# Multi-head cross-attention with similarity-biased image-prompt attention, output projection and residual

A Trainium2 kernel in Tile, and a series of changes to it. Each change is traced through the code, then its result is given.

For eight batches and five head groups each, TensorE forms scores, ScalarE takes the exponentials with the negated row maximum as bias, and VectorE transposes the probabilities so that `multiplied` can contract them with the Gram matrix and the values in one pass. `finish` is a generator that normalises, builds the image-prompt softmax, projects through `wo_sb`, adds the residual and stores `out[b]`; `run` and `next` advance its pieces between later steps. The last batch has its own loop and tail, in which batch 6 and heads 0 to 15 of batch 7 use the `bd` branch of `finish`, and heads 16 to 19 use the late branch. PSUM comes from three pools: `ps_qd` with four banks, `ps_sc` and `ps_mm` with two each. Semaphores are derived from tile accesses, and listed engines keep the order of the code.

## The inputs

The reference program's inputs, by name, type and shape:

~~~text
x: float32 [8, 112, 320]
ctx_2048: float32 [8, 375, 512]
fside_S_0: float32 [112]
L0_xattn_W_q: float32 [320, 320]
L0_xattn_W_k: float32 [512, 320]
L0_xattn_W_v: float32 [512, 320]
L0_xattn_W_k_ip: float32 [512, 320]
L0_xattn_W_v_ip: float32 [512, 320]
L0_xattn_W_out: float32 [320, 320]
L0_xattn_b_out: float32 [320]
~~~

## The kernel

This version passes the check below.

~~~python
from contextlib import ExitStack
import concourse.bass as bass
import concourse.tile as tile
from concourse import mybir
from concourse.masks import make_identity
from concourse._compat import with_exitstack
F32 = mybir.dt.float32
AF = mybir.ActivationFunctionType
ALU = mybir.AluOpType
AX = mybir.AxisListType
HEADS = 20
NIP = 4
SEM_SCALE = 0.5
EPS = 1e-12
@with_exitstack
def kernel_body(
    ctx: ExitStack,
    tc: tile.TileContext,
    x: bass.AP,
    ehs: bass.AP,
    smask: bass.AP,
    w_q: bass.AP,
    w_k: bass.AP,
    w_v: bass.AP,
    w_k_ip: bass.AP,
    w_v_ip: bass.AP,
    w_out: bass.AP,
    b_out: bass.AP,
    out: bass.AP,
):
    nc = tc.nc
    P = 128
    B, S, C = x.shape
    T, E = ehs.shape[1:]
    H = HEADS
    D = C // H
    TT = T - NIP
    NT = (T + P - 1) // P
    TP = NT * P
    NE = E // P
    HC = P // D
    NC = (C + P - 1) // P
    CP = NC * P
    FULL = C // P
    REST = C - FULL * P
    RG = 32
    HN = H * NIP
    VW = NIP + 1 + D
    UW = TT + VW
    UV = UW - D
    SCALE = D ** -0.5
    N = B * NIP
    GROUP = 4
    NG = H // GROUP
    BLK = TP // RG
    QN = P // RG
    WC = [UW - c * P for c in range(NT)]
    GCOL = [sum(WC[:c]) for c in range(NT + 1)]
    GW = GCOL[NT]
    UCOL = QN * GW
    assert (H, D, NC, NT, P) == (20, 16, 3, 3, 128) and RG == 2 * D
    groups = [[i * HC + 2 * a + r for a in range(GROUP)] for i in range(2) for r in range(2)]
    groups.append([2 * HC + a for a in range(GROUP)])
    const = ctx.enter_context(tc.tile_pool(name="const", bufs=1))
    io = ctx.enter_context(tc.tile_pool(name="io", bufs=2))
    work = ctx.enter_context(tc.tile_pool(name="work", bufs=2))
    small = ctx.enter_context(tc.tile_pool(name="small", bufs=3))
    dram = ctx.enter_context(tc.tile_pool(name="dram", bufs=2, space=bass.MemoryType.DRAM))
    ps_qd = ctx.enter_context(tc.tile_pool(name="ps_qd", bufs=4, space=bass.MemoryType.PSUM))
    ps_sc = ctx.enter_context(tc.tile_pool(name="ps_sc", bufs=2, space=bass.MemoryType.PSUM))
    ps_mm = ctx.enter_context(tc.tile_pool(name="ps_mm", bufs=2, space=bass.MemoryType.PSUM))
    def bank(name, spare=False):
        if spare:
            return ps_sc.tile([P, 512], F32, tag="sc", name=name)
        return ps_mm.tile([P, 512], F32, tag="mm", name=name)
    engines = {mybir.EngineType.PE, mybir.EngineType.SP, mybir.EngineType.DVE}
    ctx.enter_context(tc.manual_schedule(engines=engines))
    prologue = ctx.enter_context(ExitStack())
    prologue.enter_context(tc.manual_schedule())
    x_sb = const.tile([S, B, C], F32, tag="x_sb", name="x_sb")
    wq_sb = const.tile([P, NC, CP], F32, tag="wq_sb", name="wq_sb")
    wk_sb = const.tile([P, NE, CP], F32, tag="wk_sb", name="wk_sb")
    wv_sb = const.tile([P, NE, C + REST], F32, tag="wv_sb", name="wv_sb")
    wip = work.tile([P, UCOL], F32, tag="u", name="wip")
    wkip_sb = wip[:, : NE * CP].rearrange("p (e f) -> p e f", f=CP)
    wvip_sb = wip[:, NE * CP : NE * (CP + C)].rearrange("p (e f) -> p e f", f=C)
    wo_sb = const.tile([P, NC, C], F32, tag="wo_sb", name="wo_sb")
    ip_sb = const.tile([N, E], F32, tag="ip_sb", name="ip_sb")
    sm_sb = const.tile([S, 1], F32, tag="sm_sb", name="sm_sb")
    bias_sb = const.tile([S, C], F32, tag="bias_sb", name="bias_sb")
    def load_channels(eng, t, w):
        eng.dma_start(t[:, :FULL, :C], w[: FULL * P, :].rearrange("(i p) f -> p i f", p=P))
        eng.dma_start(t[:REST, FULL, :C], w[FULL * P :, :])
    def load_embed(eng, t, w):
        eng.dma_start(t[:, :, :C], w.rearrange("(e p) f -> p e f", p=P))
    def spread(eng, t):
        v = t[:, :, FULL * P :].rearrange("p k (a r d) -> p k a r d", r=2, d=D)
        for a in (3, 2, 1):
            eng.tensor_copy(v[:, :, a, 0, :], v[:, :, a // 2, a % 2, :])
        eng.memset(v[:, :, :, 1, :], 0.0)
    def load_ctx(b):
        ct = io.tile([P, NT, E], F32, tag="ct", name=f"ct_{b}")
        for c in range(NT):
            rows = min(P, T - c * P)
            some = rows - rows % 16
            nc.sync.dma_start(ct[:some, c, :], ehs[b, c * P : c * P + some, :])
            if some < rows:
                nc.sync.dma_start(ct[some:rows, c, :], ehs[b, c * P + some : c * P + rows, :])
        return ct
    loaded = {0: load_ctx(0)}
    nc.scalar.dma_start(ip_sb, ehs[:, TT:, :])
    wv_in = work.tile([P, BLK, P], F32, tag="xgT", name="wv_in")
    wv_in = wv_in.rearrange("p j k -> p (j k)")[:, : NE * C].rearrange("p (e f) -> p e f", f=C)
    load_embed(nc.sync, wv_in, w_v)
    nc.sync.dma_start(x_sb[:, 0, :], x[0])
    load_channels(nc.sync, wq_sb, w_q)
    load_embed(nc.sync, wk_sb, w_k)
    loaded[1] = load_ctx(1)
    ident = const.tile([P, P], F32, tag="ident", name="ident")
    make_identity(nc, ident)
    nc.gpsimd.memset(wq_sb[REST:, FULL, :], 0.0)
    half = const.tile([P, P], F32, tag="half", name="half")
    nc.gpsimd.memset(half, 1.0)
    for q in range(QN):
        nc.gpsimd.memset(half[q * RG : (q + 1) * RG, q * RG : (q + 1) * RG], 0.5)
    hmask = const.tile([P, HC], F32, tag="hmask", name="hmask")
    nc.vector.tensor_reduce(
        hmask, ident.rearrange("p (h d) -> p h d", d=D), AX.X, ALU.add
    )
    nc.vector.tensor_scalar_mul(hmask, hmask, SCALE)
    emask = const.tile([P, 2], F32, tag="emask", name="emask")
    nc.vector.tensor_reduce(
        emask, hmask.rearrange("p (g r) -> p r g", r=2), AX.X, ALU.add
    )
    ug = const.tile([P, GCOL[NT]], F32, tag="ug", name="ug")
    for c in range(NT):
        nc.gpsimd.memset(ug[:, GCOL[c + 1] - D - 1 : GCOL[c + 1] - D], 1.0)
        nc.gpsimd.memset(ug[:, GCOL[c + 1] - D : GCOL[c + 1]], 0.0)
    NX = 2
    x_ring = []
    for i in range(NX):
        xt = const.tile([P, QN, TP], F32, tag=f"xg_{i}", name=f"xg_{i}")
        nc.gpsimd.memset(xt, 0.0)
        x_ring.append(xt)
    attn_ring = []
    for i in range(2):
        attn_ring.append(const.tile([S, CP], F32, tag=f"attn_{i}", name=f"attn_{i}"))
    k3 = const.tile([P, NT, GROUP, 2, D], F32, tag="k3", name="k3")
    def more_constants():
        nc.gpsimd.memset(k3[:, :, :, 1, :], 0.0)
        nc.gpsimd.memset(wo_sb[REST:, FULL, :], 0.0)
        for at in attn_ring:
            nc.gpsimd.memset(at[:, C:], 0.0)
    ipT = const.tile([P, NE, N], F32, tag="ipT", name="ipT")
    ipnT = const.tile([P, NE, N], F32, tag="ipnT", name="ipnT")
    kipb = const.tile([P, NC, B, HC, NIP], F32, tag="kipb", name="kipb")
    vipd = dram.tile([N, C], F32, tag="vipd", name="vipd", bufs=1)
    vipx = dram.tile([2, H, NIP, C], F32, tag="vipx", name="vipx", bufs=1)
    def order_values():
        wv_by = wv_sb[:, :, :C].rearrange("p e (a g d) -> p e a g d", g=NG, d=D)
        for i in range(FULL):
            nc.vector.tensor_copy(
                wv_by[:, :, :, 2 * i : 2 * i + 2, :],
                wv_in[:, :, i * P : (i + 1) * P].rearrange("p e (a r d) -> p e a r d", r=2, d=D),
            )
        nc.vector.tensor_copy(
            wv_by[:, :, :, 2 * FULL, :],
            wv_in[:, :, FULL * P :].rearrange("p e (a d) -> p e a d", d=D),
        )
    def normalised_prompts():
        sq = work.tile([N, E], F32, tag="ipn", name="ipsq", bufs=1)
        ss = small.tile([N, 1], F32, tag="ipss", name="ipss", bufs=1)
        nc.vector.tensor_tensor_reduce(
            out=sq, in0=ip_sb, in1=ip_sb, scale=1.0, scalar=0.0, op0=ALU.mult, op1=ALU.add,
            accum_out=ss,
        )
        nc.vector.tensor_scalar_max(ss, ss, EPS * EPS)
        rn = small.tile([N, 1], F32, tag="iprn", name="iprn", bufs=1)
        nc.scalar.activation(rn, ss, AF.Sqrt)
        nc.vector.reciprocal(rn, rn)
        ipn = work.tile([N, E], F32, tag="ipn", name="ipn", bufs=1)
        nc.vector.tensor_scalar(ipn, ip_sb, rn, 0.5, op0=ALU.mult, op1=ALU.mult)
        yield
        for src, dst, n in ((ipn, ipnT, "n"), (ip_sb, ipT, "r")):
            ps = bank(f"ps_ipT{n}")
            for e in range(NE):
                nc.tensor.transpose(
                    ps[:, e * N : (e + 1) * N], src[:, e * P : (e + 1) * P], ident[:N, :N]
                )
            nc.vector.tensor_copy(
                dst, ps[:, : NE * N].rearrange("p (e n) -> p e n", n=N)
            )
        yield
    def prompt_projections():
        spread(nc.gpsimd, wkip_sb)
        for i in range(NC):
            ps = bank(f"ps_kip{i}")
            for e in range(NE):
                nc.tensor.matmul(
                    ps[:, :N],
                    wkip_sb[:, e, i * P : (i + 1) * P],
                    ipT[:, e, :],
                    start=(e == 0),
                    stop=(e == NE - 1),
                )
            kip = work.tile([P, N], F32, tag="kip", name=f"kip_{i}")
            nc.scalar.copy(kip, ps[:, :N])
            nc.vector.tensor_tensor(
                kipb[:, i],
                kip.rearrange("p (b n) -> p b n", n=NIP).unsqueeze(2).to_broadcast([P, B, HC, NIP]),
                hmask.unsqueeze(1).unsqueeze(3).to_broadcast([P, B, HC, NIP]),
                ALU.mult,
            )
            yield
        ps = bank("ps_vip")
        for e in range(NE):
            nc.tensor.matmul(
                ps[:N, :C], ipT[:, e, :], wvip_sb[:, e, :], start=(e == 0), stop=(e == NE - 1)
            )
        vip = work.tile([N, C], F32, tag="vip", name="vip", bufs=1)
        nc.scalar.copy(vip, ps[:N, :C])
        yield
        nc.sync.dma_start(vipd, vip)
        yield
    queries = {}
    pairs = [[0]] + [list(range(b, min(b + 2, B))) for b in range(1, B, 2)]
    def project_queries(bs):
        n = len(bs)
        xT = work.tile([P, NC, 2 * S], F32, tag="xT", name=f"xT_{bs[0]}", bufs=1)
        qT = work.tile([P, NC, 2 * S], F32, tag="qT", name=f"qT_{bs[0]}", bufs=2)
        qm = work.tile([P, NC, 2, 2 * S], F32, tag="qm", name=f"qm_{bs[0]}", bufs=2)
        for j, b in enumerate(bs):
            queries[b] = (qT, qm, j)
        nc.gpsimd.memset(xT[REST:, FULL, :], 0.0)
        for i in range(NC):
            cn = min(P, C - i * P)
            if bs[0] == 0:
                ps = ps_qd.tile([P, 512], F32, tag="qd", name=f"ps_x_0_{i}")
            else:
                ps = bank(f"ps_x_{bs[0]}_{i}", spare=bs[0] > 1 and i > 0)
            for j, b in enumerate(bs):
                nc.tensor.transpose(
                    ps[:cn, j * S : (j + 1) * S], x_sb[:, b, i * P : i * P + cn], ident[:S, :S]
                )
            nc.scalar.copy(xT[:cn, i, : n * S], ps[:cn, : n * S])
            yield
        for i in range(NC):
            ps = bank(f"ps_q_{bs[0]}_{i}")
            for j in range(NC):
                nc.tensor.matmul(
                    ps[:, : n * S],
                    wq_sb[:, j, i * P : (i + 1) * P],
                    xT[:, j, : n * S],
                    start=(j == 0),
                    stop=(j == NC - 1),
                )
            for r in range(2 if i < FULL else 1):
                nc.vector.tensor_scalar_mul(
                    qm[:, i, r, : n * S], ps[:, : n * S], emask[:, r : r + 1]
                )
            nc.scalar.copy(qT[:, i, : n * S], ps[:, : n * S])
            yield
    st = {}
    def load_next(b):
        if 2 <= b < B:
            loaded[b] = load_ctx(b)
    def begin(b):
        s = st[b] = dict(ct=loaded.pop(b))
        s["ctxT"] = work.tile([P, NE, TP], F32, tag="ctxT", name=f"ctxT_{b}")
        nc.gpsimd.memset(s["ctxT"][:, :, T:], 0.0)
        s["kT"] = work.tile([P, NC, TT], F32, tag="kT", name=f"kT_{b}")
        s["vext"] = work.tile([P, NT, C + REST], F32, tag="vext", name=f"vext_{b}", bufs=1)
        s["k3"] = k3
        s["vd"] = dram.tile([TP, C], F32, tag="vd", name=f"vd_{b}")
        s["u"] = work.tile([P, UCOL], F32, tag="u", name=f"u_{b}")
        s["vr"] = work.tile([P, BLK, NG, D], F32, tag="vr", name=f"vr_{b}")
        s["ipl"] = work.tile([S, H, NIP], F32, tag="ipl", name=f"ipl_{b}")
        s["ss"] = work.tile([S, H], F32, tag="ss", name=f"ss_{b}")
        s["pvs"] = work.tile([S, H, VW], F32, tag="pvs", name=f"pvs_{b}")
        s["vip"] = work.tile([S, NIP, H, D], F32, tag="vipb", name=f"vip_{b}")
    def region(b, c):
        u = st[b]["u"].rearrange("p (q w) -> p q w", w=GW)
        return u[:, :, GCOL[c] : GCOL[c + 1]]
    def transposed_context(b):
        begin(b)
        s = st[b]
        ct, ctxT = s["ct"], s["ctxT"]
        for c in range(NT):
            rows = min(P, TT - c * P)
            ps = bank(f"ps_c_{b}_{c}", spare=b > 1 and c > 0)
            for e in range(NE):
                nc.tensor.transpose(
                    ps[:, e * P : e * P + rows],
                    ct[:rows, c, e * P : (e + 1) * P],
                    ident[:rows, :rows],
                )
            o = ctxT[:, :, c * P : c * P + rows]
            i = ps.rearrange("p (e t) -> p e t", t=P)[:, :, :rows]
            if c % 2 and b < 1:
                nc.vector.tensor_copy(o, i)
            else:
                nc.scalar.copy(o, i)
            yield
    def awake(n, end=False):
        if end:
            ps = ps_qd.tile([P, 512], F32, tag="qd", name=f"ps_w_{n}")
        else:
            ps = bank(f"ps_w_{n}", spare=True)
        for _ in range(n):
            nc.tensor.matmul(ps[:, :P], ident, ident, start=True, stop=True)
    def first_gram():
        ctxT = st[0]["ctxT"]
        banks = []
        for c in range(NT):
            banks.append(ps_qd.tile([P, 512], F32, tag="qd", name=f"ps_g_0_{c}"))
            if c == NT - 1:
                nc.gpsimd.tensor_copy(ctxT[:, :, TT:T], ipnT[:, :, :NIP])
            c0, c1 = c * P, min(c * P + P, T)
            for r in range(c + 1):
                for e in range(NE):
                    nc.tensor.matmul(
                        banks[r][:, c0 - r * P : c1 - r * P],
                        ctxT[:, e, r * P : (r + 1) * P],
                        ctxT[:, e, c0:c1],
                        start=(e == 0),
                        stop=(e == NE - 1),
                    )
                if c == NT - 1:
                    doubled(banks[r], r)
                yield
    def doubled(ps, c):
        t0 = c * P
        k = min(P, TT - t0)
        g = ug[:, GCOL[c] : GCOL[c] + T - t0]
        nc.scalar.mul(g, ps[:, : T - t0], 2.0)
        nc.gpsimd.tensor_tensor(g[:, :k], g[:, :k], half[:, :k], ALU.mult)
    def gram(b):
        ctxT = st[b]["ctxT"]
        nc.gpsimd.tensor_copy(ctxT[:, :, TT:T], ipnT[:, :, b * NIP : (b + 1) * NIP])
        for c in range(NT):
            t0 = c * P
            ps = bank(f"ps_g_{b}_{c}")
            for e in range(NE):
                nc.tensor.matmul(
                    ps[:, : T - t0],
                    ctxT[:, e, t0 : t0 + P],
                    ctxT[:, e, t0:T],
                    start=(e == 0),
                    stop=(e == NE - 1),
                )
            doubled(ps, c)
            yield
    def gram_to_groups(b, blocks):
        for q in blocks:
            for a in range(GROUP):
                nc.sync.dma_start(
                    st[b]["u"][a * RG : (a + 1) * RG, q * GW : (q + 1) * GW],
                    ug[q * RG : (q + 1) * RG, :],
                )
    def keys(b):
        s = st[b]
        for i in range(NC):
            ps = bank(f"ps_k_{b}_{i}")
            if b > 0 and i == FULL:
                for c in range(NT):
                    rows = min(P, TT - c * P)
                    nc.tensor.transpose(
                        ps[:, c * P : c * P + rows],
                        s["k3"][:rows, c].rearrange("p a r d -> p (a r d)"),
                        ident[:rows, :rows],
                    )
                nc.scalar.copy(s["kT"][:, i, :], ps[:, :TT])
                yield
                return
            for e in range(NE):
                nc.tensor.matmul(
                    ps[:, :TT],
                    wk_sb[:, e, i * P : (i + 1) * P],
                    s["ctxT"][:, e, :TT],
                    start=(e == 0),
                    stop=(e == NE - 1),
                )
            nc.scalar.copy(s["kT"][:, i, :], ps[:, :TT])
            yield
    def values(b):
        s = st[b]
        ctxT, vext = s["ctxT"], s["vext"]
        w = C + REST if b > 0 else C
        for c in range(NT):
            ps = bank(f"ps_v_{b}_{c}")
            for e in range(NE):
                nc.tensor.matmul(
                    ps[:, :w],
                    ctxT[:, e, c * P : (c + 1) * P],
                    wv_sb[:, e, :w],
                    start=(e == 0),
                    stop=(e == NE - 1),
                )
            nc.scalar.copy(vext[:, c, :w], ps[:, :w])
            if w > C and c == NT - 1:
                nc.gpsimd.tensor_copy(
                    s["k3"][:, :, :, 0, :],
                    vext[:, :, C:].rearrange("p c (a d) -> p c a d", d=D),
                )
            yield
    def values_to_dram(b, eng, c0=0, c1=NT):
        eng.dma_start(
            st[b]["vd"][c0 * P : c1 * P].rearrange("(c p) x -> p c x", p=P),
            st[b]["vext"][:, c0:c1, :C],
        )
    def values_to_groups(b):
        s = st[b]
        w = NG * D
        for a in range(GROUP):
            nc.sync.dma_start(
                s["vr"][a * RG : (a + 1) * RG].rearrange("p j g d -> p j (g d)"),
                s["vd"][:, a * w : (a + 1) * w].rearrange("(j i) x -> i j x", i=RG),
            )
    def prompt_values(b):
        nc.sync.dma_start(
            st[b]["vip"].rearrange("p n h d -> p (n h d)"),
            vipd[b * NIP : (b + 1) * NIP, :].rearrange("n c -> (n c)").partition_broadcast(S),
        )
    def prompt_values_by_head():
        nc.sync.dma_start(
            vipx,
            vipd[N - 2 * NIP :, :]
            .rearrange("(b n) c -> b n c", n=NIP)
            .unsqueeze(1)
            .to_broadcast([2, H, NIP, C]),
        )
    def load_prompt_values_by_head():
        bd = io.tile([P, NT, E], F32, tag="ct", name="bd")[:HN, :2, :CP]
        nc.sync.dma_start(bd[:, :, :C], vipx.rearrange("b h n c -> (h n) b c"))
        return bd
    def own_channels(bd):
        nc.gpsimd.memset(bd[:, :, C:], 0.0)
        v = bd[:, :, :C].rearrange("p b (h d) -> p b h d", d=D)
        for sign, base in ((1, 0), (-1, NIP - 1)):
            nc.gpsimd.affine_select(
                out=v,
                in_=v,
                compare_op=ALU.is_ge,
                fill=0.0,
                base=base,
                pattern=[[0, 2], [-sign * NIP, H], [0, D]],
                channel_multiplier=sign,
            )
    def placed(b, g):
        s = st[b]
        for c in range(NT):
            nc.gpsimd.tensor_copy(
                region(b, c)[:, :, UV - c * P :], s["vr"][:, c * QN : (c + 1) * QN, g, :]
            )
    def prompt_logits(b):
        s = st[b]
        qT, _, j = queries[b]
        ps = bank(f"ps_ip_{b}")
        for i in range(NC):
            heads = slice(0, HC, 1) if i < FULL else slice(0, HC, 2)
            hn = min(HC, H - i * HC)
            nc.tensor.matmul(
                ps[:S, i * HC * NIP : (i * HC + hn) * NIP],
                qT[:, i, j * S : (j + 1) * S],
                kipb[:, i, b, heads, :],
                start=True,
                stop=True,
            )
        nc.scalar.copy(s["ipl"], ps[:S, :HN].rearrange("p (h n) -> p h n", n=NIP))
        yield
    def scores(b, g, a, early=False, ps=None):
        s = st[b]
        _, qm, j = queries[b]
        i, r = g // 2, g % 2
        if early and (g + a // 2) % 2:
            ps = ps_qd.tile([P, 512], F32, tag="qd", name=f"ps_s_{b}_{g}_{a}")
        elif ps is None:
            ps = ps_sc.tile([P, 512], F32, tag="sc", name=f"ps_s_{b}_{g}_{a}")
        nc.tensor.matmul(
            ps[:S, :TT],
            qm[a * RG : (a + 1) * RG, i, r, j * S : (j + 1) * S],
            s["kT"][a * RG : (a + 1) * RG, i, :],
            start=True,
            stop=True,
        )
        s["sc", g, a] = ps
    def probabilities(b, g, a):
        s = st[b]
        ps = s.pop(("sc", g, a))
        nmx = small.tile([S, 1], F32, tag="nmx", name=f"nmx_{b}_{g}_{a}", bufs=4)
        nc.vector.tensor_reduce(nmx, ps[:S, :TT], AX.X, ALU.max, negate=True)
        if ("p", g) not in s:
            s["p", g] = work.tile([S, GROUP, TT], F32, tag="p", name=f"p_{b}_{g}", bufs=3)
        p = s["p", g][:, a, :]
        nc.scalar.activation(p, ps[:S, :TT], AF.Exp, bias=nmx)
        xg = x_ring[(b * NG + g) % NX]
        nc.sync.dma_start(
            xg[a * RG : a * RG + S // QN, :, :TT], p
        )
    def transposed(b, g):
        xg = x_ring[(b * NG + g) % NX]
        xT = work.tile([P, BLK, P], F32, tag="xgT", name=f"xgT_{b}_{g}")
        nc.vector.transpose(
            xT.rearrange("p j (k q) -> p q j k", q=QN),
            xg.rearrange("p q (j k) -> p q j k", k=RG),
        )
        st[b]["xT", g] = xT
    def multiplied(b, g):
        s = st[b]
        xT = s.pop(("xT", g))
        banks = []
        for a in range(GROUP):
            if b == B - 1 and (g, a // 2) in ((1, 0), (2, 1), (3, 1), (4, 1)):
                banks.append(bank(f"ps_qd_{b}_{g}_{a}", spare=g == 3))
            else:
                banks.append(ps_qd.tile([P, 512], F32, tag="qd", name=f"ps_qd_{b}_{g}_{a}"))
        for j in range(BLK):
            c, q = j // QN, j % QN
            for a in range(GROUP):
                nc.tensor.matmul(
                    banks[a][:S, j * RG : UW],
                    xT[a * RG : (a + 1) * RG, j, :S],
                    region(b, c)[a * RG : (a + 1) * RG, q, q * RG :],
                    start=(j == 0),
                    stop=(j == BLK - 1),
                )
            yield
        s["qd", g] = banks
    def value_sums(b, g, a0=0):
        s = st[b]
        for h, ps in list(zip(groups[g], s["qd", g]))[a0:]:
            nc.scalar.copy(s["pvs"][:, h, :], ps[:S, TT:UW])
    def shared(b, g):
        s = st[b]
        some = list(enumerate(zip(groups[g], s["qd", g])))[:2]
        t = work.tile([P, NE, TP], F32, tag="ctxT", name=f"shared_{b}_{g}")
        prods = [t[:S, a, :TT] for a, _ in some]
        p = s["p", g]
        for a, (h, ps) in some:
            if b == B - 1:
                nc.scalar.copy(s["pvs"][:, h, :], ps[:S, TT:UW])
            nc.scalar.copy(prods[a], ps[:S, :TT])
        yield
        for a, _ in some:
            nc.gpsimd.tensor_tensor(prods[a], prods[a], p[:, a, :], ALU.mult)
        yield
        for a, (h, _) in some:
            nc.scalar.activation(prods[a], prods[a], AF.Copy, accum_out=s["ss"][:, h : h + 1])
        yield
    def reduced(b, g, a0=0):
        s = st[b]
        for a, (h, ps) in list(enumerate(zip(groups[g], s.pop(("qd", g)))))[a0:]:
            junk = small.tile([S, TT], F32, tag="junk", name=f"junk_{b}_{h}", bufs=1)
            nc.vector.tensor_tensor_reduce(
                out=junk,
                in0=ps[:S, :TT],
                in1=s["p", g][:, a, :],
                scale=1.0,
                scalar=0.0,
                op0=ALU.mult,
                op1=ALU.add,
                accum_out=s["ss"][:, h : h + 1],
            )
        del s["p", g]
    def finish(b, heads=(0, H), eng=None, late=False, bd=None):
        s = st[b]
        eng = eng or nc.gpsimd
        h0, h1 = heads
        n = h1 - h0
        part = slice(h0, h1)
        def sm(name):
            return small.tile([S, H], F32, tag=name, name=f"{name}_{b}_{h0}", bufs=1)[:, :n]
        def sm4(name):
            return small.tile([S, H, NIP], F32, tag=name, name=f"{name}_{b}_{h0}", bufs=1)[:, :n]
        def over_ip(t):
            return t.unsqueeze(2).to_broadcast([S, n, NIP])
        pvs = s["pvs"][:, part]
        if not late:
            if b == B - 1:
                s["xb"] = work.tile([P, NE, TP], F32, tag="ctxT", name=f"xb_{b}")[:S, 0, :C]
            else:
                s["xb"] = work.tile([S, C], F32, tag="xb", name=f"xb_{b}", bufs=1)
            nc.gpsimd.tensor_tensor(s["xb"], x_sb[:, b, :], bias_sb, ALU.add)
        z = pvs[:, :, NIP]
        z2 = sm("z2")
        nc.vector.scalar_tensor_tensor(z2, z, EPS * EPS, z, ALU.mult, ALU.mult)
        rn = sm("rn")
        nc.vector.tensor_tensor(rn, s["ss"][:, part], z2, ALU.max)
        yield
        nc.scalar.activation(rn, rn, AF.Sqrt)
        nc.scalar.preload_act_table(AF.Exp)
        zr = sm("zr")
        nc.vector.reciprocal(zr, z)
        attn = attn_ring[b % 2]
        ah = attn[:, :C].rearrange("p (h d) -> p h d", d=D)[:, part]
        eng.tensor_tensor(
            ah, pvs[:, :, NIP + 1 :], zr.unsqueeze(2).to_broadcast([S, n, D]), ALU.mult
        )
        yield
        nc.vector.reciprocal(rn, rn)
        fu = sm4("fu")
        nc.vector.tensor_tensor(fu, pvs[:, :, :NIP], over_ip(rn), ALU.mult)
        nc.vector.scalar_tensor_tensor(fu, fu, SEM_SCALE, s["ipl"][:, part], ALU.mult, ALU.add)
        mx = sm("mx")
        nc.vector.tensor_reduce(mx, fu, AX.X, ALU.max)
        nc.vector.tensor_tensor(fu, fu, over_ip(mx), ALU.subtract)
        yield
        ex = sm4("ex")
        nc.scalar.activation(ex, fu, AF.Exp)
        yield
        sx = sm("sx")
        nc.vector.tensor_reduce(sx, ex, AX.X, ALU.add)
        rx = sm("rx")
        nc.vector.reciprocal(rx, sx)
        w = sm4("w")
        nc.vector.scalar_tensor_tensor(w, ex, sm_sb, over_ip(rx), ALU.mult, ALU.mult)
        yield
        i0, i1 = h0 * D // P, -(-h1 * D // P)
        if bd is not None:
            ps = ps_qd.tile([P, 512], F32, tag="qd", name=f"ps_wT_{b}")
            nc.tensor.transpose(
                ps[: n * NIP, :S], w.rearrange("s h n -> s (h n)"), ident[:S, :S]
            )
            wT = work.tile([P, NE, TP], F32, tag="ctxT", name=f"wT_{b}")[:, 0, :S]
            nc.scalar.copy(wT[: n * NIP], ps[: n * NIP, :S])
            yield
            ps = bank(f"ps_a_{b}_{h0}")
            for i in range(i0, i1):
                o = ps[:, i * S : (i + 1) * S]
                nc.tensor.matmul(
                    o, attn[:, i * P : (i + 1) * P], ident[:S, :S], start=True, stop=False
                )
                nc.tensor.matmul(
                    o,
                    bd[: n * NIP, i * P : (i + 1) * P],
                    wT[: n * NIP],
                    start=False,
                    stop=True,
                )
            aT = work.tile([P, NC, S], F32, tag="aT", name=f"aT_{b}_{h0}")
            nc.scalar.copy(
                aT[:, i0:i1], ps[:, i0 * S : i1 * S].rearrange("p (i s) -> p i s", s=S)
            )
            yield
            s["o"] = bank(f"ps_o_{b}", spare=True)
            for i in range(i0, i1):
                nc.tensor.matmul(
                    s["o"][:S, :C], aT[:, i, :], wo_sb[:, i, :], start=(i == 0), stop=(i == NC - 1)
                )
            if h1 < H:
                yield
                return
            yield
        else:
            yield from prompt_sums_and_projection(
                b, s, eng, part, n, h0, h1, i0, i1, w, attn, ah, late
            )
        ob = work.tile([S, C], F32, tag="ob", name=f"ob_{b}", bufs=1)
        nc.vector.tensor_tensor(ob, s["o"][:S, :C], s["xb"], ALU.add)
        yield
        nc.sync.dma_start(out[b], ob)
        del st[b]
        yield
    def prompt_sums_and_projection(b, s, eng, part, n, h0, h1, i0, i1, w, attn, ah, late):
        wv = work.tile([S, NIP, H, D], F32, tag="wv", name=f"wv_{b}_{h0}", bufs=1)[:, :, :n]
        eng.tensor_tensor(
            wv,
            s["vip"][:, :, part],
            w.rearrange("p h n -> p n h").unsqueeze(3).to_broadcast([S, NIP, n, D]),
            ALU.mult,
        )
        if late:
            ips = small.tile([S, GROUP, D], F32, tag="ips", name=f"ips_{b}", bufs=1)
            nc.vector.tensor_reduce(ips, wv.rearrange("p n h d -> p h d n"), AX.X, ALU.add)
            nc.vector.tensor_tensor(ah, ah, ips, ALU.add)
        else:
            eng.tensor_tensor(wv[:, :2], wv[:, :2], wv[:, 2:], ALU.add)
            eng.tensor_tensor(ah, ah, wv[:, 0], ALU.add)
            eng.tensor_tensor(ah, ah, wv[:, 1], ALU.add)
        yield
        ps = bank(f"ps_a_{b}_{h0}", spare=True)
        for i in range(i0, i1):
            nc.tensor.transpose(
                ps[:, i * S : (i + 1) * S], attn[:, i * P : (i + 1) * P], ident[:S, :S]
            )
        aT = work.tile([P, NC, S], F32, tag="aT", name=f"aT_{b}_{h0}")
        nc.scalar.copy(
            aT[:, i0:i1], ps[:, i0 * S : i1 * S].rearrange("p (i s) -> p i s", s=S)
        )
        yield
        if not late:
            s["o"] = bank(f"ps_o_{b}")
        ps = s["o"]
        for i in range(i0, i1):
            nc.tensor.matmul(
                ps[:S, :C], aT[:, i, :], wo_sb[:, i, :], start=(i == 0), stop=(i == NC - 1)
            )
        yield
    def drain(*gens):
        for gen in gens:
            for _ in gen:
                pass
    LEAD = 2
    steps = [(b, g) for b in range(B) for g in range(NG)]
    gens = {}
    def run(key, make, pieces=1):
        if key not in gens:
            gens[key] = make()
        for _ in range(pieces):
            next(gens[key], None)
    def between(b, g):
        nb = b + 1
        new = nb < B
        first = [bs for bs in pairs if bs[0] == (nb if b == 0 else nb + 1)]
        rest = [bs for bs in pairs if bs[0] == nb]
        if g == 0:
            if new:
                run(("g", nb), lambda: gram(nb), 3)
            if b == 0:
                run(("pp",), prompt_projections, NC + 1)
            if b > 0 and new:
                run(("f", b - 1), lambda: finish(b - 1))
        if g == 1:
            if new:
                run(("v", nb), lambda: values(nb), 2)
            for bs in first if b == 0 else ():
                run(("q", bs[0]), lambda: project_queries(bs), 3)
        if g == 2 and new:
            run(("v", nb), None)
            run(("k", nb), lambda: keys(nb))
            for bs in first if b == 0 else ():
                run(("q", bs[0]), None)
        if g == 2 and b > 0 and new:
            run(("f", b - 1), None, 2)
        if g == 3:
            if new:
                run(("k", nb), None, 1)
            for bs in first if b > 0 else ():
                run(("q", bs[0]), lambda: project_queries(bs), 3)
            if new:
                run(("t", b), lambda: prompt_logits(b))
            if new:
                run(("k", nb), None, 1)
            if b > 0 and new:
                run(("f", b - 1), None)
            for bs in rest:
                run(("q", bs[0]), None)
        if g == 4:
            if nb + 1 < B:
                run(("c", nb + 1), lambda: transposed_context(nb + 1))
            if b > 0 and new:
                run(("f", b - 1), None, 2)
            if nb + 1 < B:
                run(("c", nb + 1), None, 2)
            for bs in (first if b > 0 else []) + rest:
                run(("q", bs[0]), None)
            if nb == B - 1:
                run(("t", nb), lambda: prompt_logits(nb))
    prompts = normalised_prompts()
    context = transposed_context(0)
    products = first_gram()
    next(prompts)
    awake(4)
    next(context)
    awake(3)
    next(context)
    next(products)
    next(prompts)
    next(context)
    order_values()
    drain(products)
    gram_to_groups(0, range(QN))
    run(("v", 0), lambda: values(0))
    run(("q", 0), lambda: project_queries(pairs[0]), 3)
    run(("v", 0), None, 2)
    values_to_dram(0, nc.scalar)
    spread(nc.gpsimd, wq_sb)
    nc.gpsimd.tensor_copy(wv_sb[:, :, C:], wk_sb[:, :, FULL * P : C])
    spread(nc.gpsimd, wk_sb)
    run(("q", 0), None)
    run(("k", 0), lambda: keys(0))
    run(("q", 0), None)
    for a in range(GROUP):
        scores(0, 0, a, early=True)
        probabilities(0, 0, a)
    run(("q", 0), None)
    values_to_groups(0)
    for a in range(GROUP):
        scores(0, 1, a, early=True)
        probabilities(0, 1, a)
    load_embed(nc.sync, wkip_sb, w_k_ip)
    load_embed(nc.sync, wvip_sb, w_v_ip)
    nc.sync.dma_start(x_sb[:, 1:5, :], x[1:5].rearrange("b s c -> s b c"))
    load_channels(nc.sync, wo_sb, w_out)
    nc.sync.dma_start(sm_sb, smask.unsqueeze(1))
    nc.sync.dma_start(bias_sb, b_out.partition_broadcast(S))
    nc.sync.dma_start(x_sb[:, 5:, :], x[5:].rearrange("b s c -> s b c"))
    transposed(0, 0)
    placed(0, 0)
    run(("k", 0), None, 2)
    drain(transposed_context(1))
    more_constants()
    prologue.close()
    ctx.enter_context(tc.manual_schedule(engines=engines | {mybir.EngineType.Activation}))
    for n, (b, g) in enumerate(steps[:-NG]):
        coming = steps[n + LEAD]
        for j, _ in enumerate(multiplied(b, g)):
            for a in {0: (2, 3), 6: (0, 1)}.get(j, ()):
                scores(*coming, a)
                if j == 0:
                    probabilities(*coming, a)
            if j == 2:
                transposed(*steps[n + 1])
                if 1 <= g <= 3:
                    gram_to_groups(b + 1, {1: (0,), 2: (2,), 3: (3,)}[g])
                if g in (1, 2) and b > 0:
                    run(("f", b - 1), None)
        value_sums(b, g)
        if g == 2 and b > 0:
            run(("f", b - 1), None)
        for a in (0, 1):
            probabilities(*coming, a)
        if n == len(steps) - NG - 1:
            sums = shared(b, g)
            next(sums)
            reduced(b, g, 2)
        else:
            reduced(b, g)
        placed(*steps[n + 1])
        if g == 0 and b > 1:
            run(("f", b - 2), None)
        if g == 0:
            load_next(b + 2)
        elif g == 1:
            gram_to_groups(b + 1, (1,))
        elif g == 3:
            values_to_groups(b + 1)
        if g == 1 and b == 0:
            run(("pp",), None)
        if (b, g) == (B - 3, 1):
            prompt_values_by_head()
        if (b, g) == (B - 2, 1):
            bd = load_prompt_values_by_head()
        if g == NG - 1 and b < B - 2:
            prompt_values(b)
        between(b, g)
        if g == 1:
            values_to_dram(b + 1, nc.sync, 0, 2)
        if g == 2:
            values_to_dram(b + 1, nc.sync, 2)
    ctx.enter_context(
        tc.manual_schedule(
            engines=engines | {mybir.EngineType.Activation, mybir.EngineType.Pool}
        )
    )
    next(sums)
    b = B - 1
    before = ("f", b - 1)
    places = {0: {0: (2, 3), 1: (0, 1)}, 1: {0: (2, 3), 2: (0, 1)}, 2: {0: (2, 3), 2: (0, 1)}}
    for g in range(NG):
        own = {}
        for a in (0, 1) if g in places else ():
            if g == 0:
                own[a] = bank(f"ps_s_{b}_{g + LEAD}_{a}")
            elif g == 2:
                own[a] = ps_qd.tile([P, 512], F32, tag="qd", name=f"ps_s_{b}_{g + LEAD}_{a}")
        for j, _ in enumerate(multiplied(b, g)):
            for a in places.get(g, {}).get(j, ()):
                if g == 1 and a < 2:
                    own[a] = ps_qd.tile([P, 512], F32, tag="qd", name=f"ps_s_{b}_{g + LEAD}_{a}")
                scores(b, g + LEAD, a, ps=own.get(a))
                probabilities(b, g + LEAD, a)
            if j != 2:
                continue
            drain(sums)
            if g == 2:
                run(before, lambda: finish(b - 1, bd=bd[:, 0]))
            if g + 1 < NG:
                transposed(b, g + 1)
            if g == 3:
                run(before, None, 2)
                nc.scalar.preload_act_table(AF.Sqrt)
        if g <= LEAD:
            sums = shared(b, g)
            next(sums)
            value_sums(b, g, 2)
            reduced(b, g, 2)
        else:
            value_sums(b, g)
            if g == NG - 1:
                run(before, None)
                next(first)
                run(before, None)
                nc.scalar.preload_act_table(AF.Sqrt)
                run(before, None)
            reduced(b, g)
        if g + 1 < NG:
            placed(b, g + 1)
        if g <= LEAD:
            next(sums)
        if g == 0:
            run(("f", b - 2), None)
        if g == 1:
            prompt_values(b)
            own_channels(bd)
        if g == 2:
            run(before, None)
        if g == 3:
            first = finish(b, (0, FULL * HC), bd=bd[:, 1])
            next(first)
            next(first)
            run(before, None)
            next(first)
    last = finish(b, (FULL * HC, H), nc.vector, late=True)
    next(last)
    next(first)
    next(last)
    awake(3, end=True)
    next(first)
    for _ in range(2):
        next(last)
    for _ in range(2):
        next(first)
    for _ in range(4):
        next(last)
    drain(gens[before])
    drain(first)
    drain(last)
_INS = [
    "x",
    "ctx_2048",
    "fside_S_0",
    "L0_xattn_W_q",
    "L0_xattn_W_k",
    "L0_xattn_W_v",
    "L0_xattn_W_k_ip",
    "L0_xattn_W_v_ip",
    "L0_xattn_W_out",
    "L0_xattn_b_out",
]
_OUTS = [((8, 112, 320), "float32")]
def kernel(**inputs):
    import numpy as _np
    import concourse.bacc as _bacc
    import concourse.tile as _tile
    from concourse import mybir as _mybir
    from concourse.bass_utils import run_bass_kernel_spmd as _run
    nc = _bacc.Bacc("TRN2", target_bir_lowering=False, num_devices=1)
    arrays, args = {}, []
    for name in _INS:
        a = _np.ascontiguousarray(inputs[name])
        arrays[f"in_{name}_dram"] = a
        args.append(
            nc.dram_tensor(
                f"in_{name}_dram", a.shape, _mybir.dt.from_np(a.dtype), kind="ExternalInput"
            ).ap()
        )
    for i, (shape, dtype) in enumerate(_OUTS):
        dt = _mybir.dt.from_np(_np.dtype(dtype))
        args.append(nc.dram_tensor(f"out_{i}_dram", shape, dt, kind="ExternalOutput").ap())
    with _tile.TileContext(nc) as tc:
        kernel_body(tc, *args)
    r = _run(nc, [arrays], core_ids=[0])
    got = tuple(r.results[0][f"out_{i}_dram"] for i in range(len(_OUTS)))
    return got[0]
~~~

## The check

Each version is built for the chip and then run in the instruction-level simulator with its race detector on. The run must end, and the outputs must be finite and agree with the reference within bounds. A version can fail by a data race (a PSUM bank conflict among them), a semaphore race, a deadlock, NaN or inf, wrong values, a read of memory that it has not written, or a refusal by the build. The simulator fills memory that was never written with NaN and refuses most reads of bytes that still belong to an earlier tile. Tile gives a tile its slot at its first write; tiles of one tag take their slots in the order in which the code first writes them, while other ready work may be reordered; a deadlock over slots is found when the kernel is built.

## Change 1, to the kernel above

~~~diff
--- before.py
+++ after.py
@@ -586,16 +586,22 @@
         nc.vector.scalar_tensor_tensor(z2, z, EPS * EPS, z, ALU.mult, ALU.mult)
         rn = sm("rn")
         nc.vector.tensor_tensor(rn, s["ss"][:, part], z2, ALU.max)
+        zr = sm("zr")
+        attn = attn_ring[b % 2]
+        ah = attn[:, :C].rearrange("p (h d) -> p h d", d=D)[:, part]
+        def divided():
+            eng.tensor_tensor(
+                ah, pvs[:, :, NIP + 1 :], zr.unsqueeze(2).to_broadcast([S, n, D]), ALU.mult
+            )
+        if bd is not None:
+            nc.vector.reciprocal(zr, z)
+            divided()
         yield
         nc.scalar.activation(rn, rn, AF.Sqrt)
         nc.scalar.preload_act_table(AF.Exp)
-        zr = sm("zr")
-        nc.vector.reciprocal(zr, z)
-        attn = attn_ring[b % 2]
-        ah = attn[:, :C].rearrange("p (h d) -> p h d", d=D)[:, part]
-        eng.tensor_tensor(
-            ah, pvs[:, :, NIP + 1 :], zr.unsqueeze(2).to_broadcast([S, n, D]), ALU.mult
-        )
+        if bd is None:
+            nc.vector.reciprocal(zr, z)
+            divided()
         yield
         nc.vector.reciprocal(rn, rn)
         fu = sm4("fu")
@@ -617,7 +623,7 @@
         yield
         i0, i1 = h0 * D // P, -(-h1 * D // P)
         if bd is not None:
-            ps = ps_qd.tile([P, 512], F32, tag="qd", name=f"ps_wT_{b}")
+            ps = bank(f"ps_wT_{b}")
             nc.tensor.transpose(
                 ps[: n * NIP, :S], w.rearrange("s h n -> s (h n)"), ident[:S, :S]
             )
~~~

For calls with `bd`, this computes `zr` and multiplies it into the `attn_ring` tile in the first piece of `finish` rather than the second, and takes `ps_wT` from `ps_mm` instead of `ps_qd`. Two things are to be checked: whether `ps_wT` can get an `mm` slot without waiting on work queued behind it, and whether `pvs`, `zr` and `attn` are free and final at the earlier point.

`multiplied(7, 4)` takes both `mm` slots for `a` = 2 and 3, so in code order both are held when `ps_wT_6` is first written, in the sixth piece of `before`. Their last readers are the VectorE reductions of `reduced(b, g)`, later in the code but on another queue. VectorE's latest work ahead of them is `w` for batch 6 and the third piece of `first`, which need ScalarE only up to the `Sqrt` of `first`, ahead of the `wT` copy. The reductions also need the matmuls of `multiplied(7, 4)`, ahead of the transpose on TensorE. No circle forms. For its slot `ps_wT_7` waits only on earlier ScalarE copies of batch 6.

Batch 6 has all 20 heads of `pvs` copied by step (6, 4), before its first piece at `g == 2`. `first` covers heads 0 to 15, groups 0 to 3, and starts after `value_sums(7, 3)`. The single `zr` slot is consumed by `divided()` within the same piece. `attn_ring[0]` and `attn_ring[1]` were last read by the transposes of batches 4 and 5, in `between(5, 3)` and `between(6, 3)`. Every operand is final and free.

Verdict: it passes the check.

Result: the version passed the check.

## Change 2, to the kernel above

~~~diff
--- before.py
+++ after.py
@@ -923,7 +923,7 @@
         next(first)
     for _ in range(4):
         next(last)
-    drain(gens[before])
+    run(before, None)
     drain(first)
     drain(last)
 _INS = [
~~~

The last full drain of the `finish` generator for batch `B - 2` is replaced by a single advance through `run(before, None)`. Two things are to be checked: whether that one advance reaches every instruction left in the generator, up to the store into `out[b]`, and whether the single `ob` slot is released by its earlier tile before `finish` for the last batch writes it.

With `bd` and `h1 == H`, `finish` yields ten times: five pieces through `w`, then `wT`, `aT`, the `s["o"]` matmuls, the `ob` addition, and the store. `before` is advanced twice at `g == 2` (inside `j == 2` and after the loop), three times at `g == 3` (two inside, one beside `first`) and three times at `g == 4`. That is eight, so the generator rests after the `wo_sb` matmuls. `run(before, None)` has `pieces=1` and calls `next` once: it emits `nc.vector.tensor_tensor(ob, s["o"][:S, :C], s["xb"], ALU.add)` and stops at the following `yield`. `nc.sync.dma_start(out[b], ob)` is piece ten, and no later line advances `gens[before]`.

`ob` has one buffer. The batch 6 addition precedes `drain(last)`, which holds the batch 7 addition, and with no reader the batch 6 tile is released after its addition. Nothing blocks there.

The kernel ends with no write to `out[6]`. Its 112 × 320 elements remain the NaN that fills unwritten memory.

Verdict: it produces NaN or inf.

Result: the version produced NaN or inf.

~~~text
output 0 (8, 112, 320): relative error nan (under 2e-2 is asked for); farthest at (6, 0, 0): nan for 0.0504036545753479; 35840 of 286720 elements are not finite
~~~

## Change 3, to the kernel above

~~~diff
--- before.py
+++ after.py
@@ -430,12 +430,11 @@
             .to_broadcast([2, H, NIP, C]),
         )
     def load_prompt_values_by_head():
-        bd = io.tile([P, NT, E], F32, tag="ct", name="bd")[:HN, :2, :CP]
-        nc.sync.dma_start(bd[:, :, :C], vipx.rearrange("b h n c -> (h n) b c"))
+        bd = io.tile([P, NT, E], F32, tag="ct", name="bd")[:HN, :2, :C]
+        nc.sync.dma_start(bd, vipx.rearrange("b h n c -> (h n) b c"))
         return bd
     def own_channels(bd):
-        nc.gpsimd.memset(bd[:, :, C:], 0.0)
-        v = bd[:, :, :C].rearrange("p b (h d) -> p b h d", d=D)
+        v = bd.rearrange("p b (h d) -> p b h d", d=D)
         for sign, base in ((1, 0), (-1, NIP - 1)):
             nc.gpsimd.affine_select(
                 out=v,
@@ -626,14 +625,16 @@
             yield
             ps = bank(f"ps_a_{b}_{h0}")
             for i in range(i0, i1):
+                r0, r1 = i * RG, min((i + 1) * RG, n * NIP)
+                cn = (r1 - r0) // NIP * D
                 o = ps[:, i * S : (i + 1) * S]
                 nc.tensor.matmul(
                     o, attn[:, i * P : (i + 1) * P], ident[:S, :S], start=True, stop=False
                 )
                 nc.tensor.matmul(
-                    o,
-                    bd[: n * NIP, i * P : (i + 1) * P],
-                    wT[: n * NIP],
+                    o[:cn],
+                    bd[r0:r1, i * P : i * P + cn],
+                    wT[r0:r1],
                     start=False,
                     stop=True,
                 )
@@ -923,7 +924,7 @@
         next(first)
     for _ in range(4):
         next(last)
-    drain(gens[before])
+    run(before, None)
     drain(first)
     drain(last)
 _INS = [
~~~

This drops the zero padding of `bd`, limits each prompt matmul to the rows and channels of its own heads, and replaces the final drain of `gens[before]` by one `run`. Two things are to be checked: whether `bd[r0:r1]` and `wT[r0:r1]` hold every nonzero term for the columns `o` later supplies to `aT`, and whether the one advance includes the `out[b]` store.

`own_channels` keeps row p of head h only where 4h ≤ p ≤ 4h + 3. Chunk `i` holds heads 8i to 8i + 7, up to head 19, so its nonzero rows are 32i to 32i + 31, up to row 79; for batch 6 the slices are 0:32, 32:64 and 64:80, with `cn` 128, 128 and 64. No term is lost, and the `attn` matmul still writes all 128 partitions of `o`.

Those slices also choose row tiles. The `bd` matmul of chunk 0 has its operands at partitions 0 to 31, that of chunk 1 at 32 to 63: two row tiles of the 32-row mode. Both write partitions 0 to 127 of `ps_a` for batch 6, at columns 0 to 111 and 112 to 223 of one 512-column bank. The Trainium skill's PSUM page says different row tiles may not access one bank at the same time and leaves the synchronisation to software. Between them stands only the `attn` matmul of chunk 1, with no semaphore wait. They race on that bank.

The single `run` is a second fault: it emits the `ob` addition but not the `out[6]` store. The race is met first, in piece seven.

Verdict: it fails with a data race.

Result: the version failed with a data race.

~~~text
PsumBankConflict: PSUM bank conflict (core 0): PE WRITE(ps_a_6_0_5457) and the earlier PE WRITE(ps_a_6_0_5457) both use PSUM bank 6, partitions 0-31, and nothing orders them: the earlier instruction is PE instruction #2632 and engine PE is only synchronized with PE instructions through #2630. PSUM collision: two Tensor Engine matmuls from different row tiles (stationary operands at SBUF partitions 0 and 32, tiling mode 32x128) write the same PSUM bank quadrant (partitions 0-127 and 0-127) without ordering. The PE array runs different row tiles of one tiling mode concurrently; on trn2 this is NRT error 1004 (PSUM_COLLISION) at 4 or more fp32 columns per matmul and silently wrong sums at 1-2 columns. Order the two with a semaphore wait, or put them on different banks. (neuron-cc's scheduler fences such pairs, in a pass concourse does not run; Tile serializes the accesses to each PSUM bank.)
[cut]
~~~
